# A change to a kernel

A Trainium2 kernel in raw Bass. Each change is traced through the code before it is run; then its result is given, and at the end why.

## The inputs

The reference program's inputs, by name, type and shape:

~~~text
x: float32 [16, 256, 128]
ctx_768: float32 [16, 64, 96]
mask_1x1xSxS2_bk0: bool [1, 1, 256, 64]
g_xattn: float32 [4]
g_ffn: float32 [4]
L0_xattn_Wq: float32 [128, 512]
L0_xattn_Wk: float32 [96, 512]
L0_xattn_Wv: float32 [96, 512]
L0_xattn_Wo: float32 [512, 128]
L0_xattn_bo: float32 [128]
L0_ffn_gate_w: float32 [8, 128]
L0_ffn_down_w: float32 [8, 64, 128]
L0_ffn_down_b: float32 [8, 64]
L0_ffn_up_w: float32 [8, 128, 64]
L0_ffn_up_b: float32 [8, 128]
L1_xattn_wq: float32 [128, 128]
L1_xattn_bq: float32 [128]
L1_xattn_wk: float32 [96, 128]
L1_xattn_bk: float32 [128]
L1_xattn_wv: float32 [96, 128]
L1_xattn_bv: float32 [128]
L1_xattn_wo: float32 [128, 128]
L1_xattn_bo: float32 [128]
L1_ffn_router_w: float32 [128, 8]
L1_ffn_router_b: float32 [8]
L1_ffn_we_gate: float32 [8, 128, 128]
L1_ffn_we_up: float32 [8, 128, 128]
L1_ffn_we_down: float32 [8, 128, 128]
L2_xattn_Wq: float32 [128, 1024]
L2_xattn_Wk: float32 [96, 1024]
L2_xattn_Wv: float32 [96, 1024]
L2_xattn_Wo: float32 [1024, 128]
L2_xattn_bo: float32 [128]
L2_ffn_gate_w: float32 [8, 128]
L2_ffn_gate_bias: float32 [8]
L2_ffn_w1: float32 [8, 128, 128]
L2_ffn_w3: float32 [8, 128, 128]
L2_ffn_w2: float32 [8, 128, 128]
L2_ffn_sw1: float32 [256, 128]
L2_ffn_sw3: float32 [256, 128]
L2_ffn_sw2: float32 [128, 256]
L3_xattn_ln_gamma: float32 [128]
L3_xattn_ln_beta: float32 [128]
L3_xattn_Wq: float32 [128, 1024]
L3_xattn_Wkv: float32 [96, 2048]
L3_xattn_Wo: float32 [1024, 128]
L3_xattn_bo: float32 [128]
L3_ffn_clip_x: float32 [1]
L3_ffn_clip_down: float32 [1]
L3_ffn_w_gate: float32 [352, 128]
L3_ffn_w_up: float32 [352, 128]
L3_ffn_w_down: float32 [128, 352]
~~~

## The kernel

This version passes the check below. Parts that the changes do not touch are left out, as marked.

~~~python
from contextlib import ExitStack
import concourse.bass as bass
from concourse import mybir
F32 = mybir.dt.float32
BF16 = mybir.dt.bfloat16
F32R = mybir.dt.float32r
U8 = mybir.dt.uint8
ALU = mybir.AluOpType
ACT = mybir.ActivationFunctionType
AX = mybir.AxisListType
ds = bass.ds
P = 128
BATCHES = 16
SEQ = 256
D = 128
KEYS = 64
DC = 96
TILES = BATCHES * SEQ // P
BANK = 512
GROUPS = TILES // 4
EPS = 1e-5
EXPERTS = 8
UP0 = 2 * EXPERTS * P
MAGIC = 12582912.0
QMAX = 127.0
NEG = -1e30
BIG = 3e38
# ... lines 28 to 41 left out
ATTN = []
for _l, (_heads, _dh, _rows) in enumerate([(8, 64, DC), (16, 8, DC + 1), (16, 64, DC), (16, 64, DC)]):
    ATTN.append(Layer(_l, _heads, _dh, _rows, ATTN[:]))
FIRST, LAST = -5, 36
OPENING = (-5, -4, -3)
OPENING_EXPERT = {0: -5, 2: -4, 4: -3}
class Signals:
    def __init__(self, sem):
# ... lines 50 to 59 left out
        self.f3_loaded = sem("f3_loaded")
        self.consts_made = sem("consts_made")
        self.consts2 = sem("consts2")
        self.tg_made = sem("tg_made")
# ... lines 64 to 71 left out
        self.n_evac = sem("n_evac")
# ... lines 73 to 171 left out
def opening(step):
    for t in OPENING:
        step(t, t % 4, t // 4)
def beside(step, t, between):
    step(t, t % 4, t // 4, between)
def steps(eng, step):
    for t in range(OPENING[-1] + 1, 4):
        step(t, t % 4, t // 4)
    with eng.Fori(1, 6) as i:
        for r in range(4):
            step(4 * i + r, r, i)
    for t in range(24, LAST):
        step(t, t % 4, t // 4)
def is_tile(n):
    return not isinstance(n, int) or 0 <= n < TILES
def is_pair(n):
    return not isinstance(n, int) or 0 <= n < BATCHES // 2
def is_batch(b):
    return not isinstance(b, int) or 0 <= b < BATCHES
def done(eng, sem, n):
    if not isinstance(n, int) or n >= 0:
        eng.wait_ge(sem, n + 1)
def link(eng, sm, count):
    def step_done(ins):
        count[0] += 1
        ins.then_inc(sm, 1)
        eng.wait_ge(sm, count[0])
    return step_done
def flamingo_program(nc, io):
    with ExitStack() as ctx:
        def sb(name, shape, dt=F32):
            return ctx.enter_context(nc.sbuf_tensor(name, shape, dt))
        def ps(name, shape, dt=F32):
            return ctx.enter_context(nc.psum_tensor(name, shape, dt))
        def sem(name):
            return ctx.enter_context(nc.semaphore(name))
        S = [ps("S0", [P, 1024]), ps("S1", [P, 1024])]
        PT = ps("PT", [P, 1024])
        GV = ps("GV", [P, BANK])
        OX = ps("OX", [P, BANK])
        halves = lambda t: (t[:, 0:BANK], t[:, BANK:2 * BANK])
        m_banks = [halves(PT), halves(S[0])]
        n_banks = [(GV[:, :], OX[:, :]), halves(S[1])]
        def wT_bank(c):
            return halves(S[1 - c // 2 % 2])[c % 2]
# ... lines 217 to 221 left out
        G = arena[:, 4096:8192].rearrange("p (n c) -> p n c", n=4)
        V = arena[:, 8192:10240].rearrange("p (n c) -> p n c", n=2)
# ... lines 224 to 230 left out
        M = sb("M", [P, 16, D])
        N = sb("N", [P, 16, D])
        ctx_b = sb("ctx_b", [P, 2, KEYS])
        ident = sb("ident", [P, P])
        ident_bf = sb("ident_bf", [P, P], BF16)
        ones = sb("ones", [P, P])
        neg_half = sb("neg_half", [P, 1])
        eps = sb("eps", [P, 1])
# ... lines 239 to 339 left out
            def load(dst, src, sm):
                sp.dma_start(dst, src).then_inc(sm, 16)
# ... lines 342 to 404 left out
        W_LOADS = [64, 160, 224, 288]
        @block.gpsimd
        def _(pool):
            pool.memset(ident[:, :], 0.0).then_inc(s.consts_made, 1)
            pool.memset(ones[:, :], 1.0).then_inc(s.consts_made, 1)
            pool.memset(neg_half[:, :], -0.5).then_inc(s.consts_made, 1)
            pool.memset(eps[:, :], EPS).then_inc(s.consts_made, 1)
            pool.memset(magic[:, :], MAGIC).then_inc(s.consts_made, 1)
            pool.memset(neg_magic[:, :], -MAGIC).then_inc(s.consts_made, 1)
            pool.memset(hmask[:, :], 1.0).then_inc(s.consts_made, 1)
            pool.memset(q_in[:, :, :, :], 0.0).then_inc(s.consts_made, 1)
            pool.iota(rev[:, :], pattern=[[-1, 8]], base=8, channel_multiplier=0,
                      allow_small_or_imprecise_dtypes=True).then_inc(s.consts_made, 1)
            pool.wait_ge(s.consts_made, 9)
            pool.affine_select(out=ident[:, :], in_=ident[:, :], compare_op=ALU.not_equal, fill=1.0, base=0,
                               pattern=[[-1, P]], channel_multiplier=1).then_inc(s.consts2, 1)
# ... lines 421 to 426 left out
            def attention(a):
                steps_of_layer = sum(TILES * (1 if b.l != 3 else 6) for b in ATTN[:a.l])
                per = 6 if a.l == 3 else 1
                def step(t, r, i, between=None):
                    T = a.tile0 + t
                    b = 2 * i + (r + 3) // 2
                    if r % 2 == 1 and is_batch(b):
                        par = ((r + 3) // 2) % 2
                        done(pool, s.v_done, a.fill0 + a.halves * (b - 2) + a.halves - 1)
                        pool.tensor_copy(ctx_b[0:DC + 1, par, :], ctxT[0:DC + 1, ds(b * KEYS, KEYS)]).then_inc(s.ctx_b_done, 1)
                    n = t + 4
                    if is_tile(n):
                        j = r
                        done(pool, s.mv_done, a.tile0 + n)
                        pool.tensor_tensor(rstd[:, j, 0:1], mv[:, j, 1:2], eps[:, :], ALU.add).then_inc(s.rstd_step, 1)
                        pool.wait_ge(s.rstd_step, steps_of_layer + per * n + 1)
                        if a.l != 3:
                            pool.tensor_tensor(rstd[:, j, 1:2], rstd[:, j, 0:1], neg_half[:, :], ALU.pow).then_inc(s.rstd_done, 1)
                        else:
                            pool.tensor_tensor(rstd[:, j, 2:3], rstd[:, j, 0:1], neg_half[:, :], ALU.pow).then_inc(s.rstd_step, 1)
                            pool.wait_ge(s.rstd_step, steps_of_layer + per * n + 2)
                            pool.tensor_tensor(rstd[:, j, 3:4], mv[:, j, 1:2], rstd[:, j, 2:3], ALU.mult).then_inc(s.rstd_step, 1)
                            pool.wait_ge(s.rstd_step, steps_of_layer + per * n + 3)
                            pool.tensor_tensor(rstd[:, j, 3:4], rstd[:, j, 3:4], rstd[:, j, 2:3], ALU.mult).then_inc(s.rstd_step, 1)
                            pool.wait_ge(s.rstd_step, steps_of_layer + per * n + 4)
                            pool.tensor_tensor(rstd[:, j, 3:4], rstd[:, j, 3:4], eps[:, :], ALU.add).then_inc(s.rstd_step, 1)
                            pool.wait_ge(s.rstd_step, steps_of_layer + per * n + 5)
                            pool.tensor_tensor(rstd[:, j, 3:4], rstd[:, j, 3:4], neg_half[:, :], ALU.pow).then_inc(s.rstd_step, 1)
                            pool.wait_ge(s.rstd_step, steps_of_layer + per * n + 6)
                            pool.tensor_tensor(rstd[:, j, 1:2], rstd[:, j, 2:3], rstd[:, j, 3:4], ALU.mult).then_inc(s.rstd_done, 1)
                    n, q = t - 1, (r + 3) % 4
                    if is_tile(n):
                        done(pool, s.mv2_done, a.tile0 + n)
                        pool.tensor_tensor(rstd2[:, q, 0:1], mv2[:, q, 1:2], eps[:, :], ALU.add).then_inc(s.rstd2_step, 1)
                        pool.wait_ge(s.rstd2_step, a.tile0 + n + 1)
                        pool.tensor_tensor(rstd2[:, q, 1:2], rstd2[:, q, 0:1], neg_half[:, :], ALU.pow).then_inc(s.rstd2_done, 1)
                    n = t + 1
                    if is_tile(n):
                        done(pool, s.zinv_done, a.tile0 + n)
                        pr = probs[:, (r + 1) % 4, 0:a.H * KEYS].rearrange("p (h k) -> p h k", h=a.H)
                        z = zinv[:, (r + 1) % 2, 0:a.H].unsqueeze(2).to_broadcast([P, a.H, KEYS])
                        pool.tensor_tensor(pr, pr, z, ALU.mult).then_inc(s.probs_done, 1)
                    b = 2 * i + (r + 4) // 2
                    if a.l == 1 and r % 2 == 0 and is_batch(b):
                        par = ((r + 4) // 2) % 2
                        done(pool, s.scores_done, a.tile0 + 2 * b - 3)
                        src = kT[:, ds(b * KEYS, KEYS)].unsqueeze(1).to_broadcast([P, 16, KEYS])
                        msk = hmask[:, :].unsqueeze(2).to_broadcast([P, 16, KEYS])
                        pool.tensor_tensor(G[:, par, :].rearrange("p (h k) -> p h k", h=16), src, msk,
                                           ALU.mult).then_inc(s.kbd_made, 1)
                return step
            def split(high, low, src, sm, n):
                pool.tensor_copy(high, src).then_inc(sm, 1)
                pool.wait_ge(sm, n + 1)
                pool.tensor_tensor(low, src, high.bitcast(F32), ALU.subtract).then_inc(sm, 1)
            def split_tokens(l, g, par):
                split(xh[:, par, :].rearrange("p a t -> p (a t)"), xl[:, par, :].rearrange("p a t -> p (a t)"),
                      xnT[:, ds(g * BANK, BANK)], s.x_split, 2 * (GROUPS * l + g))
            def moe_splits(l):
                E, K0 = ffn_tiles[l], k0[l]
                pool.wait_ge(s.xnT_copied, TILES * l)
                for g in range(2):
                    split_tokens(l, g, slice(g, g + 1))
                with pool.Fori(2, GROUPS) as g:
                    pool.wait_ge(s.gu_done, E * g + (K0 - E))
                    split_tokens(l, g, ds(g % 2, 1))
# ... lines 493 to 538 left out
            def over_partitions(n):
                pool.wait_ge(s.amax_done, n + 1)
                pool.partition_all_reduce(gmax[:, n:n + 1], amax1[:, n:n + 1], P, bass.bass_isa.ReduceOp.max).then_inc(s.gmax_done, 1)
# ... lines 542 to 547 left out
            def add_y(g, r):
                done(pool, s.y_mul, g)
                pool.tensor_tensor(x[:, ds(4 * g, 4), :], y[:, r, :, :], x[:, ds(4 * g, 4), :], ALU.add).then_inc(s.y_done, 1)
# ... lines 551 to 556 left out
        def _(act):
# ... lines 558 to 560 left out
            def gates():
                act.wait_ge(s.gates_loaded, GATES)
                act.activation(tg[:, :], gates_in[:, :], ACT.Tanh).then_inc(s.tg_made, 1)
                act.activation(sig[:, :], clip_in[:, :], ACT.Exp, scale=-1.0).then_inc(s.sig_exp, 1)
                act.wait_ge(s.tg_made, 1)
            def prep(a, between=None):
                K = a.K
                for c in range(a.wchunks):
                    n = a.prep0 + c
                    act.wait_ge(s.wt_done, n + 1)
                    act.activation(wT[:, c, 0:P + 2 * K], wT_bank(c)[:, 0:P + 2 * K], ACT.Copy).then_inc(s.wt_evac, 1)
                if between:
                    between()
                if a.small:
                    for q in range(2):
                        act.wait_ge(s.kT_done, q + 1)
                        act.activation(kT[:, BANK * q:BANK * q + BANK], S[0][:, BANK * q:BANK * q + BANK], ACT.Copy).then_inc(s.m_evac, 1)
                for q in range(a.H // 8):
                    for out, banks, sm, func, scale in ((M, m_banks[q], s.m_evac, ACT.Copy, a.scale),
                                                        (N, n_banks[q], s.n_evac, ACT.Identity, tg[0:K, a.l:a.l + 1])):
                        if out is M and a.small:
                            continue
                        act.wait_ge(s.m_done if out is M else s.mn_done, (a.md0 if out is M else a.mn0) + q + 1)
                        by_parity = out[0:K, 8 * q:8 * q + 8, :].rearrange("p (c e) d -> p e c d", e=2)
                        for e in range(2):
                            ins = act.activation(by_parity[:, e, :, :], banks[e][0:K, :].rearrange("p (c d) -> p c d", d=D), func, scale=scale)
                        ins.then_inc(sm, 1)
            def attention(a):
                routed, rt0 = a.l in (1, 2), TILES * (a.l - 1)
                def step(t, r, i, between=None):
# ... lines 591 to 596 left out
                    if is_tile(n):
# ... lines 598 to 602 left out
                        if a.l == 3:
                            act.activation(dst, OX[:, 0:P], ACT.Identity, scale=ln_g[:, :], bias=ln_b[:, :]).then_inc(s.xT_evac, 1)
                        else:
                            act.activation(dst, OX[:, 0:P], ACT.Copy).then_inc(s.xT_evac, 1)
                    n = t - 3
                    if is_tile(n):
                        done(act, s.xT2_done, a.tile0 + n)
                        dst = xn2T[:, (r + 1) % 2, :] if routed else xnT[:, ds(n * P, P)]
                        act.activation(dst, OX[:, P:2 * P], ACT.Copy, accum_out=token_sum[:, ds(n, 1)] if a.l == 0 else None).then_inc(s.xT2_evac, 1)
                    if routed and is_tile(t - 4):
                        done(act, s.router_done, rt0 + t - 4)
                        act.activation(lg[:, ds(t - 4, 1), :].rearrange("p a e -> p (a e)"), OX[:, 3 * P:3 * P + 8],
                                       ACT.Copy).then_inc(s.router_evac, 1)
                    def filled(k):
# ... lines 617 to 663 left out
            act.wait_ge(s.f0_logits, 1)
            act.activation(lg[0:16, 0, :], OX[0:16, 0:8], ACT.Copy, scale=1.0 / SEQ).then_inc(s.f0_lg, 1)
            act.wait_ge(s.route_step, ROUTE["exp0_ready"])
            act.activation(ra[0:16, 0, :], lg[0:16, 1, :], ACT.Exp).then_inc(s.f0_exp, 1)
            prep(ATTN[1])
            act.wait_ge(s.f0_router_T, 1)
            act.activation(w0T[:, :], OX[0:8, 0:BATCHES], ACT.Copy).then_inc(s.f0_T_evac, 1)
            act.wait_ge(s.f0_cols, 1)
            act.activation(w0col[:, :, :].rearrange("p j b -> p (j b)"), GV[:, 0:64], ACT.Copy).then_inc(s.f0_T_evac, 1)
            act.wait_ge(s.f0_loaded, 64)
            def gelu(g, r):
                for j in range(4):
                    done(act, s.up0_done, 4 * g + j)
                    if j == 0:
                        done(act, s.down0_done, g - 2)
                    act.activation(h0[:, r, j, :], S[j // 2][:, BANK * (j % 2):BANK * (j % 2) + BANK], ACT.Gelu,
                                   bias=db_col[:, j:j + 1]).then_inc(s.act0_done, 1)
# ... lines 681 to 687 left out
                def one(k, e):
                    done(act, s.gu_done, k)
                    done(act, s.hid_done, k - 2)
                    act.activation(silu[:, e % 2, :], S[0][:, BANK * (e % 2):BANK * (e % 2) + BANK], ACT.Silu).then_inc(s.silu_done, 1)
# ... lines 692 to 707 left out
            def second_exp():
                act.wait_ge(s.route_step, ROUTE["exp1_ready"])
                act.activation(r2[:, :], r1[:, :], ACT.Exp).then_inc(s.route_exp, 1)
# ... lines 711 to 731 left out
            def gate3(g):
                act.activation(xnT[:, ds(g * BANK, BANK)], xnT[:, ds(g * BANK, BANK)], ACT.Identity,
                               scale=sx[:, 1:2], bias=magic[:, :]).then_inc(s.x_scaled, 1)
            def integers_x(g):
                if isinstance(g, int) and g < 2:
                    act.wait_ge(s.x01_clamped, g + 1)
                else:
                    done(act, s.xq_clamped, g - 2)
                act.activation(xq[:, ds(g, 1), :].rearrange("p a t -> p (a t)"), xnT[:, ds(g * BANK, BANK)], ACT.Identity,
                               bias=neg_magic[:, :]).then_inc(s.xq_made, 1)
            def silu_of(g, c):
                done(act, s.gu3_done, 3 * g + c)
                done(act, s.h3_done, 3 * (g - 1) + c)
                src = S[0][:, BANK * c:BANK * c + BANK] if c < 2 else PT[:, 0:BANK]
                act.activation(silu3[:, c, :], src, ACT.Silu, scale=gscale[:, c:c + 1]).then_inc(s.silu3_done, 1)
            def group3(g):
                for c in range(3):
                    silu_of(g, c)
                if not isinstance(g, int) or g + 3 < GROUPS:
                    gate3(g + 3)
                if not isinstance(g, int) or g + 2 < GROUPS:
                    integers_x(g + 2)
# ... lines 754 to 763 left out
            def scale_h2(g):
                hv = hid3[:, 2, g * BANK:(g + 1) * BANK]
                act.activation(hv, hv, ACT.Identity, scale=sx[:, 3:4], bias=magic[:, :]).then_inc(s.h2_scaled, 1)
            def integers_h(g):
                done(act, s.h_scaled, g)
                done(act, s.h2_scaled, g)
                done(act, s.down3_done, g - 2)
                act.activation(hq[:, g % 2, :, :], hid3[:, :, g * BANK:(g + 1) * BANK], ACT.Identity, bias=neg_magic[:, :]).then_inc(s.hq_made, 1)
# ... lines 772 to 778 left out
        def _(dve):
            dve.memset(ctxT[DC:P, :], 1.0).then_inc(s.ctx_ones, 1)
            def prep(a):
                if a.l:
                    dve.wait_ge(s.add_row_made, 2 * a.l)
                dve.tensor_scalar(add_row[:, :], bo_in[:, a.l, :], tg[:, a.l:a.l + 1], 1.0 / a.H, ALU.mult, ALU.mult).then_inc(s.add_row_made, 1)
                dve.wait_ge(s.add_row_made, 2 * a.l + 1)
                row = N[DC:DC + 1, 0:a.H, :]
                bias = add_row[DC:DC + 1, :].unsqueeze(1).to_broadcast([1, a.H, D])
                if a.small:
                    dve.wait_ge(s.n_evac, a.mn0 + a.H // 8)
                    dve.tensor_tensor(row, row, bias, ALU.add).then_inc(s.add_row_made, 1)
                else:
                    dve.tensor_copy(row, bias).then_inc(s.add_row_made, 1)
            def attention(a):
                H = a.H
                W = H * KEYS
                def tokens(n):
                    return x[:, ds(n, 1), :].rearrange("p a d -> p (a d)")
                def step(t, r, i, between=None):
                    if is_tile(t - 1):
                        T, xt = a.tile0 + t - 1, tokens(t - 1)
                        dve.wait_ge(s.out_done, T + 1)
                        if a.l == 3:
                            dve.scalar_tensor_tensor(out=xt, in0=OX[:, 2 * P:3 * P], scalar=mask_row[:, (r + 1) % 2:(r + 1) % 2 + 1], in1=xt,
                                                     op0=ALU.add, op1=ALU.add).then_inc(s.x_done, 1)
                        else:
                            dve.tensor_tensor(xt, OX[:, 2 * P:3 * P], xt, ALU.add).then_inc(s.x_done, 1)
                    if is_tile(t + 4):
                        dve.bn_stats(stats[:, r, :], tokens(t + 4)).then_inc(s.stats_done, 1)
# ... lines 809 to 853 left out
                    if is_tile(n):
                        T = a.tile0 + n
# ... lines 856 to 876 left out
            def at(name):
                assert ROUTE[name] == route_count[0], (name, route_count[0])
# ... lines 879 to 928 left out
            def scale0(g, r):
                for j in range(4):
                    done(dve, s.act0_done, 4 * g + j)
                    for q in range(2):
                        hv = h0[:, r, j, 256 * q:256 * q + 256]
                        ins = dve.tensor_scalar(hv, hv, w0col[:, j, ds(2 * g + q, 1)], None, ALU.mult)
                    ins.then_inc(s.gated0_done, 1)
            def add0(g, r):
                done(dve, s.down0_done, g)
                xg = x[:, ds(4 * g, 4), :].rearrange("p t d -> p (t d)")
                dve.tensor_tensor(xg, PT[:, BANK * r:BANK * r + BANK], xg, ALU.add).then_inc(s.x0_done, 1)
            scale0(0, 0)
            scale0(1, 1)
            add0(0, 0)
            prep(ATTN[1])
            dve.wait_ge(s.f3_loaded, 80)
            dve.wait_ge(s.sig_exp, 1)
            q = link(dve, s.q_step, [0])
            q(dve.tensor_reduce(q_max[:, 0:6], q_in[:, 0:2, :, :].rearrange("p a c d -> p (a c) d"), AX.X, ALU.max, apply_absolute_value=True))
            q(dve.tensor_reduce(q_max[:, 6:7], q_in[:, 2, :, :].rearrange("p c d -> p (c d)"), AX.X, ALU.max, apply_absolute_value=True))
            for n in (2, 5):
                q(dve.memset(q_max[96:P, n:n + 1], 1.0))
            q(dve.tensor_scalar(q_max[:, 0:7], q_max[:, 0:7], 1.0 / QMAX, None, ALU.mult))
            q(dve.reciprocal(q_inv[:, 0:7], q_max[:, 0:7]))
            q(dve.tensor_scalar(row_d[:, :], ident[:, :], q_max[:, 6:7], tg[:, 7:8], ALU.mult, ALU.mult))
            q(dve.tensor_scalar(sig[:, :], sig[:, :], 1.0, None, ALU.add))
            q(dve.reciprocal(sig[:, :], sig[:, :]))
            q(dve.tensor_scalar(sig[:, :], sig[:, :], 1.0 / QMAX, None, ALU.mult))
            with dve.Fori(1, 4) as i:
                scale0(2 * i, 0)
                add0(2 * i - 1, 1)
                scale0(2 * i + 1, 1)
                add0(2 * i, 0)
            step1 = attention(ATTN[1])
            opening(step1)
            add0(GROUPS - 1, 1)
            dve.wait_ge(s.x0_done, GROUPS)
            steps(dve, step1)
            def bct(v):
                return v.unsqueeze(2).to_broadcast([P, TILES, 8])
            def moe(l, step):
                E, K0 = ffn_tiles[l], k0[l]
                def product(k, e):
                    done(dve, s.silu_done, k)
                    done(dve, s.down_done, k - 2)
                    dve.tensor_tensor(hid[:, e % 2, :], S[1][:, BANK * (e % 2):BANK * (e % 2) + BANK], silu[:, e % 2, :],
                                      ALU.mult).then_inc(s.hid_done, 1)
                def gather(k, g, e):
                    done(dve, s.down_done, k)
                    done(dve, s.acc_done, k - 1)
                    for q in range(4):
                        xt = x[:, ds(4 * g + q, 1), :].rearrange("p a d -> p (a d)")
                        ins = dve.scalar_tensor_tensor(
                            out=xt, in0=PT[:, BANK * (e % 2) + P * q:BANK * (e % 2) + P * q + P],
                            scalar=gate[:, ds(4 * g + q, 1), e:e + 1].rearrange("p a b -> p (a b)"), in1=xt,
                            op0=ALU.mult, op1=ALU.add)
                    ins.then_inc(s.acc_done, 1)
                product(K0, 0)
                for e in range(E):
                    product(K0 + e + 1, (e + 1) % E)
                    gather(K0 + e, 0, e)
                with dve.Fori(1, GROUPS - 1) as g:
                    for e in range(E):
                        product(E * g + (K0 + e + 1), (e + 1) % E)
                        gather(E * g + (K0 + e), g, e)
                g = GROUPS - 1
                dve.wait_ge(s.acc_done, K0 + E * g)
                for e in range(E):
                    def product_gather():
                        if e + 1 < E:
                            product(K0 + E * g + e + 1, e + 1)
                        gather(K0 + E * g + e, g, e)
                    if e in OPENING_EXPERT:
                        beside(step, OPENING_EXPERT[e], product_gather)
                    else:
                        product_gather()
                dve.wait_ge(s.acc_done, K0 + E * GROUPS)
            dve.wait_ge(s.router_evac, TILES)
            route(dve.tensor_tensor(lg[:, :, :], lg[:, :, :],
                                    router_b[:, :].unsqueeze(1).to_broadcast([P, TILES, 8]), ALU.add))
            top2(TILES, P, lg[:, :, :], ra[:, :, :], rb[:, :, :], oh1[:, :, :], oh2[:, :, :], m1[:, :], m2[:, :], r1[:, :])
            route(dve.tensor_tensor(r1[:, :], m2[:, :], m1[:, :], ALU.subtract))
            at("exp1_ready")
            dve.wait_ge(s.route_exp, 1)
            route(dve.tensor_scalar(r1[:, :], r2[:, :], 1.0, None, ALU.add))
            route(dve.reciprocal(m1[:, :], r1[:, :]))
            route(dve.tensor_tensor(m2[:, :], r2[:, :], m1[:, :], ALU.mult))
            route(dve.tensor_tensor(ra[:, :, :], oh1[:, :, :], bct(m1[:, :]), ALU.mult))
            route(dve.tensor_tensor(rb[:, :, :], oh2[:, :, :], bct(m2[:, :]), ALU.mult))
            route(dve.tensor_tensor(ra[:, :, :], ra[:, :, :], rb[:, :, :], ALU.add))
            route(dve.tensor_scalar(gate[:, :, 0:8], ra[:, :, :], tg[:, 5:6], None, ALU.mult))
            prep(ATTN[2])
            step2 = attention(ATTN[2])
            moe(1, step2)
            steps(dve, step2)
            dve.wait_ge(s.router_evac, 2 * TILES)
            route(dve.tensor_reduce(m1[:, :], lg[:, :, :], AX.X, ALU.max))
            route(dve.tensor_tensor(lg[:, :, :], lg[:, :, :], bct(m1[:, :]), ALU.subtract))
            at("exp2_ready")
            for q in range(5):
                dve.wait_ge(s.w2_evac, q + 1)
                dve.tensor_tensor(w_low[:, BANK * q:BANK * q + BANK], S[0][:, BANK * (q % 2):BANK * (q % 2) + BANK],
                                  w_high[:, BANK * q:BANK * q + BANK].bitcast(F32), ALU.subtract).then_inc(s.w2_low, 1)
            dve.wait_ge(s.route_exp, 2)
            route(dve.tensor_reduce(r1[:, :], ra[:, :, :], AX.X, ALU.add))
            route(dve.reciprocal(r2[:, :], r1[:, :]))
            route(dve.tensor_tensor(gate[:, :, 0:8], ra[:, :, :], bct(r2[:, :]), ALU.mult))
            route(dve.tensor_tensor(lg[:, :, :], gate[:, :, 0:8], gbias[:, :].unsqueeze(1).to_broadcast([P, TILES, 8]), ALU.add))
            top2(TILES, P, lg[:, :, :], ra[:, :, :], rb[:, :, :], oh1[:, :, :], oh2[:, :, :], m1[:, :], m2[:, :], r1[:, :])
            route(dve.tensor_tensor(oh1[:, :, :], oh1[:, :, :], oh2[:, :, :], ALU.add))
            route(dve.tensor_tensor(oh2[:, :, :], gate[:, :, 0:8], oh1[:, :, :], ALU.mult))
            route(dve.tensor_scalar(gate[:, :, 0:8], oh2[:, :, :], tg[:, 6:7], None, ALU.mult))
            route(dve.tensor_copy(gate[:, :, 8:10], tg[:, 6:7].unsqueeze(1).to_broadcast([P, TILES, 2])))
            prep(ATTN[3])
            step3 = attention(ATTN[3])
            moe(2, step3)
            steps(dve, step3)
            q3 = link(dve, s.q3_step, [0])
            dve.wait_ge(s.xT2_evac, 4 * TILES)
            dve.wait_ge(s.amax_x_done, TILES)
            dve.tensor_reduce(amax1[:, 0:1], amax_x[:, :], AX.X, ALU.max).then_inc(s.amax_done, 1)
            dve.wait_ge(s.gmax_done, 1)
            q3(dve.tensor_tensor(sx[:, 0:1], gmax[:, 0:1], sig[:, 0:1], ALU.mult))
            q3(dve.reciprocal(sx[:, 1:2], sx[:, 0:1]))
            q3(dve.tensor_scalar(gscale[:, :], q_max[:, 0:6], sx[:, 0:1], None, ALU.mult))
            assert Q3["x_scale"] == 3
            def clamp(g):
                xg = xnT[:, g * BANK:(g + 1) * BANK]
                done(dve, s.x_scaled, g)
                dve.tensor_scalar(xg, xg, MAGIC + QMAX, MAGIC - QMAX - 1.0, ALU.min, ALU.max).then_inc(s.x01_clamped, 1)
            def product(g, c):
                done(dve, s.silu3_done, 3 * g + c)
                src = S[1][:, BANK * c:BANK * c + BANK] if c < 2 else PT[:, BANK:2 * BANK]
                dve.scalar_tensor_tensor(out=hid3[:, c, ds(g * BANK, BANK)], in0=src, scalar=gscale[:, 3 + c:4 + c],
                                         in1=silu3[:, c, :], op0=ALU.mult, op1=ALU.mult).then_inc(s.h3_done, 1)
            def maximum(g):
                done(dve, s.h3_done, 3 * g + 2)
                dve.tensor_reduce(amax[:, ds(g, 1)], hid3[:, :, ds(g * BANK, BANK)], AX.XY, ALU.max, apply_absolute_value=True).then_inc(s.q3_step, 1)
            clamp(0)
            clamp(1)
            for c in range(3):
                product(0, c)
            with dve.Fori(1, GROUPS) as g:
                product(g, 0)
                maximum(g - 1)
                product(g, 1)
                product(g, 2)
            maximum(GROUPS - 1)
            dve.wait_ge(s.q3_step, 3 + GROUPS)
            dve.tensor_reduce(amax1[:, 1:2], amax[:, 0:GROUPS], AX.X, ALU.max).then_inc(s.amax_done, 1)
            dve.wait_ge(s.gmax_done, 2)
            q3 = link(dve, s.q3_step, [3 + GROUPS])
            q3(dve.tensor_tensor(sx[:, 2:3], gmax[:, 1:2], sig[:, 1:2], ALU.mult))
            q3(dve.reciprocal(sx[:, 3:4], sx[:, 2:3]))
            assert Q3["h_scale"] == 3 + GROUPS + 2
            dve.wait_ge(s.q_evac, 4)
            q3(dve.tensor_scalar(row_scale[:, :], row_scale[:, :], sx[:, 2:3], None, ALU.mult))
            def scale_h(g):
                hv = hid3[:, 0:2, g * BANK:(g + 1) * BANK]
                dve.tensor_scalar(hv, hv, sx[:, 3:4], MAGIC, ALU.mult, ALU.add).then_inc(s.h_scaled, 1)
            def clamp_h(g):
                hv = hq[:, g % 2, :, :]
                done(dve, s.hq_made, g)
                dve.tensor_scalar(hv, hv, QMAX, -QMAX - 1.0, ALU.min, ALU.max).then_inc(s.h_clamped, 1)
            def scale_y(g):
                r = g % 2
                done(dve, s.down3_done, g)
                done(dve, s.y_done, g - 2)
                dve.tensor_tensor(y[:, r, :, :], PT[:, BANK * r:BANK * r + BANK].rearrange("p (t d) -> p t d", d=D),
                                  row_scale[:, :].unsqueeze(1).to_broadcast([P, 4, D]), ALU.mult).then_inc(s.y_mul, 1)
            scale_h(0)
            for g in range(-2, GROUPS):
                if g + 3 < GROUPS:
                    scale_h(g + 3)
                if g >= 0:
                    scale_y(g)
                if g + 2 < GROUPS:
                    clamp_h(g + 2)
        @block.tensor
        def _(pe):
            def mm(out, lhsT, rhs, start=True, stop=True):
                return pe.matmul(out, lhsT, rhs, start=start, stop=stop)
            pe.wait_ge(s.consts2, 4)
            pe.wait_ge(s.ctx_loaded, 16)
            for n in range(8):
                ins = pe.transpose(S[0][0:DC, P * n:P * n + P], ctx_in[:, n, :], ident[:, :])
                if n % 4 == 3:
                    ins.then_inc(s.ctxT_done, 1)
            def prep(a):
                K = a.K
                pe.wait_ge(s.attn_w_loaded, W_LOADS[a.l])
                if a.l == 0:
                    pe.wait_ge(s.ctxT_evac, 2)
                for c in range(a.wchunks):
                    if c >= 4:
                        pe.wait_ge(s.wt_evac, a.prep0 + c - 3)
                    if c == 2 and a.l == 3:
                        pe.wait_ge(s.w2_evac, 8)
                        pe.wait_ge(s.w2_low, 5)
                    o = wT_bank(c)
                    pe.transpose(o[:, 0:P], wq_in[:, c * P:c * P + P], ident[:, :])
                    pe.transpose(o[:, P:P + K], wk_in[0:K, c * P:c * P + P], ident[0:K, 0:K])
                    pe.transpose(o[:, P + K:P + 2 * K], wv_in[0:K, c * P:c * P + P], ident[0:K, 0:K]).then_inc(s.wt_done, 1)
                pe.wait_ge(s.wt_evac, a.prep0 + min(a.wchunks, 4))
                if a.small:
                    for q in range(2):
                        mm(S[0][:, BANK * q:BANK * q + BANK], wk_in[0:K, 0:P], ctxT[0:K, BANK * q:BANK * q + BANK]).then_inc(s.kT_done, 1)
                    pe.wait_ge(s.kvm_made, 1)
                for q in range(a.H // 8):
                    heads = [(h, slice(P * (h // 2 % 4), P * (h // 2 % 4) + P), slice(64 * (h % 2), 64 * (h % 2) + 64))
                             for h in range(8 * q, 8 * q + 8)]
                    if q == 1:
                        pe.wait_ge(s.wt_evac, a.prep0 + a.wchunks)
                    if not a.small:
                        for h, cols, rows in heads:
                            ins = mm(m_banks[q][h % 2][0:K, cols], wT[rows, h // 2, P:P + K], wT[rows, h // 2, 0:P])
                        ins.then_inc(s.m_done, 1)
                    for h, cols, rows in heads:
                        if a.small:
                            ins = mm(n_banks[q][h % 2][0:K, cols], kvm[:, h, :], wo_in[:, 0:P])
                        else:
                            c = h // 2
                            ins = mm(n_banks[q][h % 2][0:K, cols], wT[rows, c, P + K:P + 2 * K], wo_in[rows, c * P:c * P + P])
                    ins.then_inc(s.mn_done, 1)
                pe.wait_ge(s.m_evac, a.mn0 + a.H // 8)
                pe.wait_ge(s.n_evac, a.mn0 + a.H // 8)
            def attention(a):
                H, K = a.H, a.K
                routed, rt0 = a.l in (1, 2), TILES * (a.l - 1)
                def step(t, r, i, between=None):
                    n = t + 2
                    if is_tile(n):
                        T, p = a.tile0 + n, r % 2
                        gb = 2 * i + (r + 2) // 2
                        pe.wait_ge(s.xT_evac, T + 1)
                        done(pe, s.sub_done, T - 2)
                        if a.small:
                            pe.wait_ge(s.q1_evac, n + 1)
                            pe.wait_ge(s.kbd_made, gb + 1)
                        else:
                            pair = i + (r + 2) // 4
                            pe.wait_ge(s.g_evac, a.gfill0 + 2 * a.halves * pair + 2 * a.halves)
                            gs = ds(2 * (pair % 2) + ((r + 2) // 2) % 2, 1)
                        for k in range(a.halves):
                            o = S[p][:, BANK * k:BANK * k + BANK]
                            cols = slice(BANK * k, BANK * k + BANK)
                            if a.small:
                                ins = mm(o, qT[:, p, :], G[:, ((r + 2) // 2) % 2, cols])
                            else:
                                ins = mm(o, xT[:, p, :], G[:, gs, cols].rearrange("p a c -> p (a c)"), stop=a.l != 3)
                            if a.l == 3:
                                ins = mm(o.rearrange("p (h k) -> p h k", h=8), ident_bf[:, :],
                                         mask_add[:, p, :].unsqueeze(1).to_broadcast([P, 8, KEYS]), start=False)
                        ins.then_inc(s.scores_done, 1)
                    if is_tile(t + 3) or is_tile(t - 3) or (routed and is_tile(t - 4)):
                        if isinstance(t, int):
                            done(pe, s.x_done, a.tile0 + min(t - 1, TILES - 1))
                            if not is_tile(t - 1):
                                done(pe, s.xT_evac, a.tile0 + min(t + 2, TILES - 1))
                                done(pe, s.xT2_evac, a.tile0 + max(min(t - 4, TILES - 1), -1))
                                if routed:
                                    done(pe, s.router_evac, rt0 + max(t - 5, -1))
                        else:
                            pe.wait_ge(s.x_done, a.tile0 + t)
                    if routed and is_tile(t - 4):
                        pe.wait_ge(s.xT2_evac, a.tile0 + t - 3)
                        if a.l == 1:
                            pe.wait_ge(s.f1_loaded, 64)
                        mm(OX[:, 3 * P:3 * P + 8], xn2T[:, r % 2, :], router_w[:, :] if a.l == 1 else gwT[:, 1, :]).then_inc(s.router_done, 1)
                    if is_tile(t + 3):
                        pe.wait_ge(s.xn_done, a.tile0 + t + 4)
                        pe.transpose(OX[:, 0:P], xn[:, (r + 3) % 2, :], ident[:, :]).then_inc(s.xT_done, 1)
                    if is_tile(t - 3):
                        pe.wait_ge(s.xn2_done, a.tile0 + t - 2)
                        pe.transpose(OX[:, P:2 * P], xn2[:, (r + 1) % 2, :], ident[:, :]).then_inc(s.xT2_done, 1)
                    def fill(k):
                        if r % 2 == 1:
                            pair, kk = i + (r + 5) // 4, k + (a.halves if r == 1 else 0)
                            if a.small or not is_pair(pair):
                                return
                            if k == 0:
                                done(pe, s.v_evac, a.fill0 + a.halves * (2 * i + (r + 3) // 2) - 1)
                                if isinstance(t, int) and t == FIRST + 2:
                                    done(pe, s.g_evac, a.gfill0 + kk - 1)
                                if a.l == 0:
                                    pe.wait_ge(s.ctxT_evac, 2)
                            else:
                                done(pe, s.g_evac, a.gfill0 + 2 * a.halves * pair + kk - 1)
                            for h in range(4):
                                ins = mm(GV[:, P * h:P * h + P], M[0:K, 4 * kk + h, :], ctxT[0:K, ds(pair * P, P)])
                            ins.then_inc(s.g_done, 1)
                        else:
                            b = 2 * i + (r + 2) // 2
                            if not is_batch(b):
                                return
                            par = ((r + 2) // 2) % 2
                            if k == 0:
                                pe.wait_ge(s.ctx_b_done, BATCHES * a.l + b + 1)
                                m = b + 1 if not isinstance(b, int) else min(b + 1, BATCHES - 1)
                                if a.small:
                                    pe.wait_ge(s.q1_evac, t + 3)
                                else:
                                    done(pe, s.g_evac, a.gfill0 + a.halves * m + a.halves - 1)
                            else:
                                done(pe, s.v_evac, a.fill0 + a.halves * b + k - 1)
                                if a.small:
                                    pe.wait_ge(s.q1_evac, t + 4)
                            rhs = N[0:DC + 1, 8 * k:8 * k + 8, :].rearrange("p (c e) d -> p e c d", e=2)
                            for e in range(2):
                                ins = mm(GV[64 * e:64 * e + 64, :].rearrange("p (c d) -> p c d", d=D), ctx_b[0:DC + 1, par, :], rhs[:, e, :, :])
                            ins.then_inc(s.v_done, 1)
                    if a.halves == 2:
                        fill(0)
                    def turn(k):
                        pe.wait_ge(s.probs_done, a.tile0 + t + 1)
                        done(pe, s.turned_evac, a.half0 + a.halves * (t - 1) + k)
                        for c in range(4):
                            o = BANK * k + P * c
                            ins = pe.transpose(PT[:, o:o + P], probs[:, r, o:o + P], ident[:, :])
                        ins.then_inc(s.turned, 1)
                    def output():
                        vb = 2 * i + r // 2
                        pe.wait_ge(s.v_evac, a.fill0 + a.halves * vb + a.halves)
                        if is_tile(t + 3):
                            pe.wait_ge(s.xT_evac, a.tile0 + t + 4)
                        if is_tile(t - 3):
                            pe.wait_ge(s.xT2_evac, a.tile0 + t - 2)
                        if routed and is_tile(t - 4):
                            pe.wait_ge(s.router_evac, rt0 + t - 3)
                        for c in range(a.C):
                            if c % 4 == 0:
                                done(pe, s.turned_evac, a.half0 + a.halves * t + c // 4)
                            ins = mm(OX[:, 2 * P:3 * P], pT[:, r % 2, P * c:P * c + P], V[:, (r // 2) % 2, P * c:P * c + P],
                                     start=(c == 0), stop=(c == a.C - 1))
                        ins.then_inc(s.out_done, 1)
                    if is_tile(t):
                        turn(0)
                    if is_tile(t) and a.halves == 2:
                        turn(1)
                    if a.small and is_tile(t + 3):
                        pe.wait_ge(s.xT_evac, a.tile0 + t + 4)
                        if r % 2 == 0:
                            done(pe, s.v_evac, a.fill0 + a.halves * (2 * i + (r + 2) // 2))
                        else:
                            done(pe, s.v_evac, a.fill0 + a.halves * (2 * i + (r + 1) // 2) + a.halves - 1)
                        mm(GV[:, 0:P], wq1, xT[:, (r + 3) % 2, :]).then_inc(s.q1_done, 1)
                    if between:
                        between()
                    if not a.small:
                        fill(a.halves - 1)
                    if is_tile(t):
                        output()
                    if a.small:
                        fill(1)
                return step
            prep(ATTN[0])
            pe.wait_ge(s.add_row_made, 2)
            step = attention(ATTN[0])
            opening(step)
            steps(pe, step)
            pe.wait_ge(s.mask_made, 5)
            pe.wait_ge(s.xT2_evac, TILES)
            pe.wait_ge(s.f0_loaded, 64)
            pe.wait_ge(s.small_loaded, SMALL)
            for q in range(2):
                for j in range(4):
                    src = down_in[:, j, :] if q == 0 else up_in[:, j, :]
                    ins = pe.transpose(S[0][:, BANK * q + P * j:BANK * q + P * j + P], src, ident[:, :])
                ins.then_inc(s.w0_done, 1)
            for n in range(2):
                ins = pe.transpose(GV[:, 8 * n:8 * n + 8], gw_in[:, n, :], ident[0:8, 0:8])
            pe.transpose(GV[:, 16:20], db_in[:, :], ident[0:4, 0:4]).then_inc(s.gwT_done, 1)
            pe.wait_ge(s.gwT_evac, 1)
            pe.wait_ge(s.route_step, ROUTE["pooled"])
            mm(OX[0:16, 0:8], pooled[:, :], gwT[:, 0, :]).then_inc(s.f0_logits, 1)
            pe.wait_ge(s.w0_evac, 2)
            pe.wait_ge(s.w0_low, 1)
            pe.wait_ge(s.f0_lg, 1)
            prep(ATTN[1])
            pe.wait_ge(s.route_step, ROUTE["gates0"])
            pe.transpose(OX[0:8, 0:BATCHES], lg[0:16, 2, :], ident[0:16, 0:16]).then_inc(s.f0_router_T, 1)
            pe.wait_ge(s.f0_T_evac, 1)
            pe.wait_ge(s.sel_step, 3)
            for j in range(4):
                ins = mm(GV[:, 16 * j:16 * j + 16], sel_e[:, j, :], w0T[:, :])
            ins.then_inc(s.f0_cols, 1)
            def up0(g, r):
                pe.wait_ge(s.x_split, 2 * g + 2)
                for j in range(4):
                    done(pe, s.act0_done, 4 * (g - 1) + j)
                    o = S[j // 2][:, BANK * (j % 2):BANK * (j % 2) + BANK]
                    cols = slice(UP0 + P * j, UP0 + P * j + P)
                    mm(o, w_low[:, cols], xh[:, r, :], stop=False)
                    mm(o, w_high[:, cols], xl[:, r, :], start=False, stop=False)
                    mm(o, w_high[:, cols], xh[:, r, :], start=False).then_inc(s.up0_done, 1)
            def down0(g, r):
                done(pe, s.gated0_done, 4 * g + 3)
                done(pe, s.x0_done, g - 2)
                for q in range(4):
                    o = PT[:, BANK * r + P * q:BANK * r + P * q + P]
                    for j in range(4):
                        mm(o, h0[:, r, j, P * q:P * q + P], w0[:, 4 + j, :], start=(j == 0), stop=False)
                    ins = mm(o, ones[0:8, :], w0bias[:, ds(2 * g + q // 2, 1), :].rearrange("p a d -> p (a d)"), start=False)
                ins.then_inc(s.down0_done, 1)
            up0(0, 0)
            up0(1, 1)
            pe.wait_ge(s.gates_made, 1)
            down0(0, 0)
            up0(2, 0)
            down0(1, 1)
            up0(3, 1)
            down0(2, 0)
            with pe.Fori(2, 4) as i:
                up0(2 * i, 0)
                down0(2 * i - 1, 1)
                up0(2 * i + 1, 1)
                down0(2 * i, 0)
            down0(GROUPS - 1, 1)
            pe.wait_ge(s.wq1_copied, 1)
            step1 = attention(ATTN[1])
            opening(step1)
            pe.wait_ge(s.x0_done, GROUPS)
            def moe(l, step, down_w):
                E, K0 = ffn_tiles[l], k0[l]
                def gate_up(k, g, e):
                    if e == 0:
                        pe.wait_ge(s.x_split, 2 * GROUPS * l + 2 * g + 2)
                    par = slice(g % 2, g % 2 + 1) if isinstance(g, int) else ds(g % 2, 1)
                    high, low = (v[:, par, :].rearrange("p a t -> p (a t)") for v in (xh, xl))
                    for n, sm in enumerate((s.silu_done, s.hid_done)):
                        done(pe, sm, k - 2)
                        cols = slice(P * (E * n + e), P * (E * n + e) + P)
                        o = S[n][:, BANK * (e % 2):BANK * (e % 2) + BANK]
                        mm(o, w_low[:, cols], high, stop=False)
                        mm(o, w_high[:, cols], low, start=False, stop=False)
                        ins = mm(o, w_high[:, cols], high, start=False)
                    ins.then_inc(s.gu_done, 1)
                def down(k, e):
                    done(pe, s.hid_done, k)
                    done(pe, s.acc_done, k - 2)
                    for q in range(4):
                        o = BANK * (e % 2) + P * q
                        ins = mm(PT[:, o:o + P], hid[:, e % 2, P * q:P * q + P], down_w[:, e, :])
                    ins.then_inc(s.down_done, 1)
                if l == 1:
                    pe.wait_ge(s.w_split, 2)
                gate_up(K0, 0, 0)
                for e in range(E):
                    gate_up(K0 + e + 1, (e + 1) // E, (e + 1) % E)
                    down(K0 + e, e)
                with pe.Fori(1, GROUPS - 1) as g:
                    for e in range(E):
                        gate_up(E * g + (K0 + e + 1), g + (e + 1) // E, (e + 1) % E)
                        down(E * g + (K0 + e), e)
                g = GROUPS - 1
                for e in range(E):
                    def next_gate_up():
                        if e + 1 < E:
                            gate_up(K0 + E * g + e + 1, g, e + 1)
                    if e in OPENING_EXPERT:
                        beside(step, OPENING_EXPERT[e], next_gate_up)
                    else:
                        next_gate_up()
                    down(K0 + E * g + e, e)
            pe.wait_ge(s.add_row_made, 4)
            steps(pe, step1)
            pe.wait_ge(s.router_evac, TILES)
            prep(ATTN[2])
            step2 = attention(ATTN[2])
            moe(1, step2, moe1[:, 2, :, :])
            pe.wait_ge(s.hid_done, k0[2])
            pe.wait_ge(s.add_row_made, 6)
            steps(pe, step2)
            pe.wait_ge(s.f2_loaded, 96)
            for q in range(8):
                if q >= 2:
                    pe.wait_ge(s.w2_evac, q - 1)
                    pe.wait_ge(s.w2_low, min(q - 1, 5))
                for n in range(4 * q, min(30, 4 * q + 4)):
                    o = BANK * (q % 2) + P * (n % 4)
                    ins = pe.transpose(S[0][:, o:o + P], moe2_in[:, n // 10, n % 10, :], ident[:, :])
                ins.then_inc(s.w2_done, 1)
            pe.wait_ge(s.router_evac, 2 * TILES)
            prep(ATTN[3])
            step3 = attention(ATTN[3])
            moe(2, step3, moe2_down)
            pe.wait_ge(s.hid_done, k0[2] + GROUPS * 10)
            pe.wait_ge(s.add_row_made, 8)
            steps(pe, step3)
            pe.wait_ge(s.q_step, Q3["weights"])
            pe.wait_ge(s.q_round, 11)
            for n in range(3):
                if n == 2:
                    pe.wait_ge(s.q_evac, 1)
                for c in range(3):
                    ins = pe.transpose(S[n % 2][:, P * c:P * c + P], q_in[:, n, c, :], ident[:, :])
                ins.then_inc(s.q_done, 1)
            mm(GV[:, 0:D], ones[:, :], row_d[:, :]).then_inc(s.q3_rs, 1)
            pe.wait_ge(s.q_evac, 4)
            def gate_up3(g):
                done(pe, s.xq_made, g)
                rhs = xq[:, ds(g, 1), :].rearrange("p a t -> p (a t)")
                for c in range(3):
                    done(pe, s.silu3_done, 3 * (g - 1) + c)
                    mm(S[0][:, BANK * c:BANK * c + BANK] if c < 2 else PT[:, 0:BANK], wq3[:, 0, c, :], rhs)
                    done(pe, s.h3_done, 3 * (g - 1) + c)
                    mm(S[1][:, BANK * c:BANK * c + BANK] if c < 2 else PT[:, BANK:2 * BANK], wq3[:, 1, c, :], rhs).then_inc(s.gu3_done, 1)
            gate_up3(0)
            with pe.Fori(1, GROUPS) as g:
                gate_up3(g)
            def down3(g, r):
                done(pe, s.h_clamped, g)
                if not isinstance(g, int) or g >= 2:
                    done(pe, s.y_mul, g - 2)
                for q in range(4):
                    for c in range(3):
                        ins = mm(PT[:, BANK * r + P * q:BANK * r + P * q + P], hq[:, r, c, P * q:P * q + P], wq3[:, 2, c, :],
                                 start=(c == 0), stop=(c == 2))
                ins.then_inc(s.down3_done, 1)
            pe.wait_ge(s.h3_done, 3 * GROUPS)
            down3(0, 0)
            down3(1, 1)
            with pe.Fori(1, 4) as i:
                for r in range(2):
                    down3(2 * i + r, r)
GATES = 5 * 16
SMALL = 11 * 16
ROUTE = {"pooled": 1, "exp0_ready": 3, "gates0": 23, "exp1_ready": 36, "exp2_ready": 45}
Q3 = {"inverses": 6, "weights": 10, "x_scale": 3, "h_scale": 3 + GROUPS + 2}
_INS = ["x", "ctx_768", "mask_1x1xSxS2_bk0", "g_xattn", "g_ffn",
        "L0_xattn_Wq", "L0_xattn_Wk", "L0_xattn_Wv", "L0_xattn_Wo", "L0_xattn_bo",
        "L0_ffn_gate_w", "L0_ffn_down_w", "L0_ffn_down_b", "L0_ffn_up_w", "L0_ffn_up_b",
        "L1_xattn_wq", "L1_xattn_bq", "L1_xattn_wk", "L1_xattn_bk", "L1_xattn_wv", "L1_xattn_bv",
        "L1_xattn_wo", "L1_xattn_bo",
        "L1_ffn_router_w", "L1_ffn_router_b", "L1_ffn_we_gate", "L1_ffn_we_up", "L1_ffn_we_down",
        "L2_xattn_Wq", "L2_xattn_Wk", "L2_xattn_Wv", "L2_xattn_Wo", "L2_xattn_bo",
        "L2_ffn_gate_w", "L2_ffn_gate_bias", "L2_ffn_w1", "L2_ffn_w3", "L2_ffn_w2", "L2_ffn_sw1", "L2_ffn_sw3",
        "L2_ffn_sw2",
        "L3_xattn_ln_gamma", "L3_xattn_ln_beta", "L3_xattn_Wq", "L3_xattn_Wkv", "L3_xattn_Wo", "L3_xattn_bo",
        "L3_ffn_clip_x", "L3_ffn_clip_down", "L3_ffn_w_gate", "L3_ffn_w_up", "L3_ffn_w_down"]
def kernel(**inputs):
    import numpy as np
    import concourse.bacc as bacc
    from concourse.bass_utils import run_bass_kernel_spmd
    nc = bacc.Bacc("TRN2", target_bir_lowering=False, num_devices=1)
    arrays, io = {}, {}
    for name in _INS:
        a = np.ascontiguousarray(inputs[name])
        arrays[f"in_{name}"] = a
        io[name] = nc.dram_tensor(f"in_{name}", a.shape, mybir.dt.from_np(a.dtype), kind="ExternalInput").ap()
    io["out"] = nc.dram_tensor("out", (BATCHES, SEQ, D), F32, kind="ExternalOutput").ap()
    flamingo_program(nc, io)
    got = run_bass_kernel_spmd(nc, [arrays], core_ids=[0])
    return got.results[0]["out"]
~~~

## The check

Each version is built for the chip and then run in the instruction-level simulator with its race detector on. The run must end, and the outputs must be finite and agree with the reference within bounds. A version can fail by a data race, a semaphore race, a deadlock, NaN or inf, wrong values, a read of memory that it has not written, or a refusal by the build. The simulator fills memory that was never written with NaN and refuses most reads of bytes that still belong to an earlier tile.

## Change 1, to the kernel above

~~~diff
--- before.py
+++ after.py
@@ -1108,12 +1108,18 @@
         def _(pe):
             def mm(out, lhsT, rhs, start=True, stop=True):
                 return pe.matmul(out, lhsT, rhs, start=start, stop=stop)
+            def keep_busy(count, bank):
+                for _ in range(count):
+                    mm(bank[:, 0:P], ones[:, :], ones[:, :])
+            pe.wait_ge(s.consts_made, 2)
+            keep_busy(WARM_UP, OX)
             pe.wait_ge(s.consts2, 4)
             pe.wait_ge(s.ctx_loaded, 16)
             for n in range(8):
                 ins = pe.transpose(S[0][0:DC, P * n:P * n + P], ctx_in[:, n, :], ident[:, :])
                 if n % 4 == 3:
                     ins.then_inc(s.ctxT_done, 1)
+            keep_busy(2, OX)
             def prep(a):
                 K = a.K
                 pe.wait_ge(s.attn_w_loaded, W_LOADS[a.l])
@@ -1150,6 +1156,8 @@
                             c = h // 2
                             ins = mm(n_banks[q][h % 2][0:K, cols], wT[rows, c, P + K:P + 2 * K], wo_in[rows, c * P:c * P + P])
                     ins.then_inc(s.mn_done, 1)
+                if a.l == 0:
+                    keep_busy(6, S[0])
                 pe.wait_ge(s.m_evac, a.mn0 + a.H // 8)
                 pe.wait_ge(s.n_evac, a.mn0 + a.H // 8)
             def attention(a):
@@ -1453,6 +1461,7 @@
                     down3(2 * i + r, r)
 GATES = 5 * 16
 SMALL = 11 * 16
+WARM_UP = 8
 ROUTE = {"pooled": 1, "exp0_ready": 3, "gates0": 23, "exp1_ready": 36, "exp2_ready": 45}
 Q3 = {"inverses": 6, "weights": 10, "x_scale": 3, "h_scale": 3 + GROUPS + 2}
 _INS = ["x", "ctx_768", "mask_1x1xSxS2_bk0", "g_xattn", "g_ffn",
~~~

### Trace

1. The hunks, in order.
 - PE prologue: adds `keep_busy(count, bank)`, which issues `mm(bank[:, 0:P], ones[:, :], ones[:, :])`; adds `pe.wait_ge(s.consts_made, 2)` and `keep_busy(WARM_UP, OX)`.
 - After the eight ctx transposes: `keep_busy(2, OX)`.
 - In `prep`, for `a.l == 0`, after `mn_done`: `keep_busy(6, S[0])`.
 - Module level: `WARM_UP = 8`.

2. Names. `WARM_UP` is a module global bound at import, and it is read only when `kernel` calls `flamingo_program`. `ones`, `OX` and `S` are closures made before the block. `keep_busy` is defined before `prep` in the same function. Its `_` loop variable is local to it.

3. Operands. `ones` is `[P, P]` fp32 in SBUF, so stationary and moving are both 128x128 from partition 0. The output is 128 partitions by 128 fp32 columns, 512 bytes of one 2 KiB bank. `OX` is one bank; `S[0][:, 0:128]` lies in the first of two. The dtypes match `mm(GV[:, 0:D], ones[:, :], row_d[:, :])`. TensorE writes PSUM only, so this is legal.

4. Is `ones` written before the first read? Pool issues `memset(ident)`, then `memset(ones)`, each with `.then_inc(s.consts_made, 1)`, then seven more increments, then waits for 9. Value 2 is meant to be ident plus ones. Could `neg_half` supply the second count before `ones` finishes? The Trainium skill (GPSIMD Engine Reference) says each core begins its share of the next instruction after its share of this one, and an instruction completes only when all eight cores are done. So memset k+1 cannot complete before memset k, and count 2 implies that `ones` has landed.

5. Can another increment meet that wait? The nine printed Pool increments equal the `pool.wait_ge(s.consts_made, 9)` target, so a tenth incrementer that nothing orders against them or that wait would make that wait ambiguous. All come from one engine in sequence. The threshold 2 stays satisfied as the value climbs to 9; nothing printed clears it. The Pool waits for nothing from PE here, so no cycle forms.

6. Does anything overwrite `ones` while PE reads it? Pool's later memsets target other tensors, and `affine_select` writes `ident`. No printed instruction writes `ones` again.

7. First eight matmuls in `OX`. No printed engine touches OX earlier. The next PE work, `pe.transpose(S[0][0:DC, ...])`, uses S[0]; ACT's evacuation of ctxT therefore concerns S[0]. The two further OX matmuls run beside that evacuation in another bank.

8. Who uses OX next? `n_banks[0] = (GV, OX)`: layer 0's N matmuls write `OX[0:K, cols]`, with `start=True`. The Trainium skill (TensorE page) states that MATMULs start and complete in program order, so those land after the dummies. ACT reads them only after `mn_done`, and reads `banks[e][0:K]`, all four 128-column groups written by heads h, h//2 % 4 = 0..3. No dummy value of 128.0 survives in what is read.

9. The six matmuls in S[0] are the riskiest. Layer 0 has 8 heads of 64, 512 columns; the H loop runs q=0 only. The heads use `wT[..., h // 2, ...]`, chunks 0..3. `wT_bank`: c=0,1 use S[1]; c=2,3 use S[0] halves. Might ACT still be copying chunk 2 out of `S[0][:, 0:320]`? Before the M matmuls stands `pe.wait_ge(s.wt_evac, a.prep0 + min(a.wchunks, 4))`, value 4, so all four copies are complete. The ctxT content in S[0] was released by `pe.wait_ge(s.ctxT_evac, 2)`.

10. What does ACT read during those six? M from `m_banks[0]`, which is PT, and N from GV and OX. `m_banks[1]`, S[0], belongs to q=1, which layer 0 never reaches. No bank is shared. The `between` argument passed to ACT's prep 0 is left out.

11. The next use of S[0] is scores: tile 0 writes `S[0]` with the default `start=True`, clearing the written bits of its bank. PE order keeps it after the dummies, and every read follows `scores_done`. The stale 128.0 values are replaced over all 512 columns.

12. Semaphore placement. The dummies carry no increments. `mn_done` and `ctxT_done` stay attached to the same real instructions as before, so no count shifts. Later layers skip the branch.

13. Weighing. No fault remains. The riskiest new access is the write to S[0] in prep 0, closed by the `wt_evac` wait of 4; next comes the early read of `ones`, closed by in-order Pool completion at count 2. The expectation is that the version passes.

Verdict before the run: it passes the check (chance of passing: 94 in 100).

### Result

The version passed the check.

## Why change 1 passed

A near version failed with a data race:

~~~text
PsumBankConflict: PSUM bank conflict (core 0): Activation READ(OX) and the earlier PE WRITE(OX) both use PSUM bank 7, partitions 0-31, and nothing orders them: the earlier instruction is PE instruction #61 and engine Activation is only synchronized with PE instructions through #54.
Prior Instruction I-7740 :  PE Matmult out=[dt.float32@OX_set:[[512, 128], [1, 128]]] in=[dt.float32@ones_set:[[128, 128], [1, 128]], dt.float32@ones_set:[[128, 128], [1, 128]]] start_tensor_calc=True stop_tensor_calc=True tile_size=(128, 128) tile_position=(0, 0) 
[cut]
~~~

From that version to this one:

~~~diff
--- before.py
+++ after.py
@@ -1109,9 +1109,9 @@
             def mm(out, lhsT, rhs, start=True, stop=True):
                 return pe.matmul(out, lhsT, rhs, start=start, stop=stop)
-            def keep_busy(count):
+            def keep_busy(count, bank):
                 for _ in range(count):
-                    mm(OX[:, 0:P], ones[:, :], ones[:, :])
+                    mm(bank[:, 0:P], ones[:, :], ones[:, :])
             pe.wait_ge(s.consts_made, 2)
-            keep_busy(WARM_UP)
+            keep_busy(WARM_UP, OX)
             pe.wait_ge(s.consts2, 4)
             pe.wait_ge(s.ctx_loaded, 16)
@@ -1120,5 +1120,5 @@
                 if n % 4 == 3:
                     ins.then_inc(s.ctxT_done, 1)
-            keep_busy(4)
+            keep_busy(2, OX)
             def prep(a):
                 K = a.K
@@ -1158,5 +1158,5 @@
                     ins.then_inc(s.mn_done, 1)
                 if a.l == 0:
-                    keep_busy(7)
+                    keep_busy(6, S[0])
                 pe.wait_ge(s.m_evac, a.mn0 + a.H // 8)
                 pe.wait_ge(s.n_evac, a.mn0 + a.H // 8)
@@ -1462,5 +1462,5 @@
 GATES = 5 * 16
 SMALL = 11 * 16
-WARM_UP = 14
+WARM_UP = 8
 ROUTE = {"pooled": 1, "exp0_ready": 3, "gates0": 23, "exp1_ready": 36, "exp2_ready": 45}
 Q3 = {"inverses": 6, "weights": 10, "x_scale": 3, "h_scale": 3 + GROUPS + 2}
~~~

The easiest place to break was the tail of layer 0's `prep`. After `.then_inc(s.mn_done, 1)` ACT may read the N banks, `n_banks[0]`, which are GV and OX, while PE has only afterwards its `n_evac` wait. Filler matmuls issued between the two must therefore use neither bank, nor PT, which `m_banks[0]` occupies.

`keep_busy(6, S[0])` keeps to that. Layer 0 evacuates only q=0, and S[0]'s earlier `wT` chunks were released by the wait on `wt_evac` before the M matmuls.

The near version had `keep_busy(7)` writing `OX[:, 0:P]` at the same place. Its message says ACT reads OX and is synchronized with PE only through #54, while the writer, reading `ones` twice, is #61. The gap of 7 equals the seven fillers. Counting the near version's matmuls and transposes gives 14 + 8 + 4 + 12 + 8 + 8 = 54 up to the last N matmul, with four `wT` chunks of three transposes, so #54 is the matmul carrying `mn_done` and #61 is the seventh filler. The changed bank argument removes that conflict.

The deciding rule is the PSUM page's: two engines may not access one bank and quadrant at once, so a semaphore must separate them. The message applies it.

The trace in hindsight. Steps 9 and 10 decided it: S[0] is free after `wt_evac`, and ACT's reads are PT, GV and OX. Recounts agree: nine `consts_made` increments, 128 + 2·96 = 320 columns, heads 0 to 7 filling four column groups in each of GV and OX. Step 7's naming of ACT as the ctxT evacuator, step 9's four chunks and target value 4, and step 11's "every read follows `scores_done`" rest partly on left-out lines. The pass settles those doubts for the simulator only; no run on a chip is shown.

To carry over. When filler matmuls are added after a semaphore increment that releases PSUM banks to another engine, check that their target bank is not among those being read until the evacuation wait.
